# A change to a kernel

A Trainium2 kernel in Tile for eight cores. Each change is traced through the code before it is run; then its result is given, and at the end why.

## The inputs

From the reference program:

~~~python
kernel_name = 'mk_decoder_preln_d1_seqx_r4_683c66'
~~~

The reference program's inputs, by name, type and shape, before any split over the cores:

~~~text
x: bfloat16 [32, 128, 256]
ctx_1024: bfloat16 [32, 128, 256]
L0_attn_Wq: bfloat16 [256, 256]
L0_attn_bq: bfloat16 [256]
L0_attn_Wk: bfloat16 [256, 256]
L0_attn_bk: bfloat16 [256]
L0_attn_Wv: bfloat16 [256, 256]
L0_attn_bv: bfloat16 [256]
L0_attn_Wo: bfloat16 [256, 256]
L0_attn_bo: bfloat16 [256]
L0_xattn_Wq: bfloat16 [256, 256]
L0_xattn_Wk: bfloat16 [256, 256]
L0_xattn_Wv: bfloat16 [256, 256]
L0_ffn_w1_w: bfloat16 [1024, 256]
L0_ffn_w1_s: bfloat16 [1024]
L0_ffn_w2_w: bfloat16 [1024, 256]
L0_ffn_w2_s: bfloat16 [1024]
L0_ffn_h1_w: bfloat16 [1024, 1024]
L0_ffn_h1_s: bfloat16 [1024]
L0_ffn_h2_w: bfloat16 [1024, 1024]
L0_ffn_h2_s: bfloat16 [1024]
L0_ffn_w3_w: bfloat16 [256, 1024]
L0_ffn_w3_s: bfloat16 [256]
~~~

## The kernel

This version passes the check below. Parts that the changes do not touch are left out, as marked.

~~~python
from contextlib import ExitStack
from concourse import mybir
F32 = mybir.dt.float32
BF16 = mybir.dt.bfloat16
ACT = mybir.ActivationFunctionType
ALU = mybir.AluOpType
AX = mybir.AxisListType
ENG = mybir.EngineType
# ... lines 9 to 14 stand in the diff
    return {
        "x": (EIGHT, None, None),
        "ctx_1024": (EIGHT, None, None),
        "L0_ffn_w1_w": rows,
        "L0_ffn_w2_w": rows,
        "L0_ffn_h1_w": rows,
        "L0_ffn_h2_w": rows,
        "L0_ffn_w3_w": rows,
        "L0_ffn_w1_s": vec,
        "L0_ffn_w2_s": vec,
        "L0_ffn_h1_s": vec,
        "L0_ffn_h2_s": vec,
# ... lines 27 to 67 stand in the diff
        self.kind, self.dtype = kind, dtype
        self.rels, self.slot, self.t = 0, None, None
    def __getitem__(self, k):
        return self.t[k]
class Op:
    def __init__(self, eng, cost, fn, deps, acq, rel, table, rows):
        self.eng, self.cost, self.fn, self.deps = eng, cost, fn, deps
        self.acq, self.rel, self.table, self.rows = acq, rel, table, rows
        self.end, self.weight = None, 0.8 if rows else 1.0
# ... lines 77 to 90 left out
class Plan:
    KINDS = {"mm": (0, 1, 2, 3), "f": (2, 3, 0, 1), "s": (4, 5, 6, 7)}
    def __init__(self, idle):
        self.ops = []
        self.idle = idle
    def op(self, eng, cost, fn, deps=(), acq=(), rel=(), table=None, rows=False):
        o = Op(eng, cost, fn, [d for d in deps if d is not None], list(acq), list(rel), table, rows)
        for b in o.rel:
# ... lines 99 to 104 stand in the diff
        return o
    def order(self, sequence):
        free = {e: 0.0 for e in ("PE", "ACT", "DVE", "POOL", "WIRE")}
        slot_free = [0.0] * 8
        table, rows = "exp", False
        s_left = sum(1 for o in self.ops if any(b.kind == "s" for b in o.acq))
        out, clock = [], Clock()
        for i in sequence:
            o = self.ops[i]
            t, pick = max(free[o.eng], self.after(o)), []
            for b in o.acq:
# ... lines 116 to 120 left out
            if o.eng == "PE":
# ... lines 122 to 132 left out
                rows = o.rows
            if o.table and o.table != table:
                cost += 1283
                table = o.table
# ... lines 137 to 150 left out
    def after(o):
        t = 0.0
        for d in o.deps:
            if d.eng != o.eng:
                t = max(t, d.end + (0 if d.eng == "X" else 350 if d.eng == "WIRE" or o.eng == "WIRE" else 190))
            elif o.eng not in ("PE", "WIRE"):
                t = max(t, d.end + 125)
        return t
def kernel(tc, ins, outs):
    nc = tc.nc
    pe, dve, act, pool, sp = nc.tensor, nc.vector, nc.scalar, nc.gpsimd, nc.sync
    out = outs[0]
    zeros = {}
    def idle(slot, n):
        t = pp.tile([128, 512], F32, name="idle", tag=f"p{slot}", bufs=1)
# ... lines 166 to 172 stand in the diff
        pp = stack.enter_context(tc.psum_pool(name="ps", bufs=1))
        def single(shape, dtype, name):
            return cp.tile(shape, dtype, name=name)
        def psum(b):
            n = 512 if b.dtype == F32 else 1024
            b.t = pp.tile([128, n], b.dtype, name=f"ps{b.slot}", tag=f"p{b.slot}", bufs=1)
        class Buf:
            def __init__(self, shape, dtype, name, bufs):
                self.args = (shape, dtype, name, bufs)
                self.t = None
            def __getitem__(self, k):
                if self.t is None:
                    shape, dtype, name, bufs = self.args
                    self.t = wp.tile(shape, dtype, name=name, bufs=bufs)
                return self.t[k]
        ident = single([128, 128], BF16, "ident")
        pool.memset(ident[:], 0.0)
        pool.affine_select(out=ident[:], in_=ident[:], compare_op=ALU.not_equal, fill=1.0,
                           base=0, pattern=[[-1, 128]], channel_multiplier=1)
# ... lines 192 to 198 left out
        ones = single([128, 128], BF16, "ones")
# ... lines 200 to 205 left out
        wnat, nat, came = {}, {}, {}
        def load_w(eng, n, t):
            wnat[n] = single([128, 2, 256], BF16, n)
            eng.dma_start(out=wnat[n][:], in_=ins["L0_" + n].rearrange("(m p) i -> p m i", p=128))
            came[n] = plan.at(t)
        def load_ffn(eng, n, p, when):
            t = single([p, ins["L0_ffn_" + n + "_w"].shape[1]], BF16, n + "n")
            s = single([p, 1], BF16, n + "s")
            eng.dma_start(out=t[:], in_=ins["L0_ffn_" + n + "_w"][:, :])
            eng.dma_start(out=s[:], in_=ins["L0_ffn_" + n + "_s"][:].unsqueeze(1))
            nat[n] = (t, s)
# ... lines 217 to 223 stand in the diff
        came["x"] = [plan.at(2270)] + [plan.at(4300)] * 3
        bo = single([128, 256], BF16, "bo")
        for i, n in enumerate(("bq", "bk", "bv")):
            (sp, act)[i % 2].dma_start(out=bias[0:1, i, :], in_=ins["L0_attn_" + n][:].unsqueeze(0))
        came["bias"] = plan.at(5000)
        act.activation(out=warm[:], in_=halfneg[:], func=ACT.Exp)
        sp.dma_start(out=ctx_bf[:], in_=ins["ctx_1024"].rearrange("b s d -> s b d"))
        came["ctx"] = plan.at(6500)
        sp.dma_start(out=bo[:], in_=ins["L0_attn_bo"][:].unsqueeze(0).broadcast_to([128, 256]))
        bv = single([128, 256], BF16, "bv")
        sp.dma_start(out=bv[:], in_=ins["L0_attn_bv"][:].unsqueeze(0).broadcast_to([128, 256]))
        came["bo"] = plan.at(7900)
        load_w(sp, "xattn_Wk", 7000)
        load_ffn(sp, "w1", 128, 8000)
        load_ffn(sp, "w2", 128, 8500)
        load_w(sp, "xattn_Wv", 8800)
        load_w(sp, "attn_Wo", 9300)
        load_w(sp, "xattn_Wq", 9800)
        load_ffn(sp, "h1", 128, 10500)
        load_ffn(sp, "h2", 128, 11500)
        load_ffn(sp, "w3", 32, 12500)
        par = single([128, 2], F32, "par")
# ... lines 246 to 255 stand in the diff
                               base=0, pattern=[[-32, 4], [-16, 2], [-1, 16]], channel_multiplier=1)
        def mk_par():
            dve.tensor_reduce(out=par[:], in_=band[:].rearrange("p j a d -> p a j d"), axis=AX.XY, op=ALU.add)
            dve.tensor_scalar(out=parq[:], in0=par[:], scalar1=0.25, scalar2=None, op0=ALU.mult)
        def mk_causal():
            pool.memset(causal[:], 1.0)
            pool.affine_select(out=causal[:], in_=causal[:], compare_op=ALU.is_ge, fill=0.0,
                               base=0, pattern=[[0, 4], [1, 128]], channel_multiplier=-1)
# ... lines 264 to 287 stand in the diff
                cost = (n / 1.92 if half else n / 0.96) + 66
                return op("DVE", cost, lambda: dve.tensor_copy(out=dst(), in_=src()), deps, rel=rel)
            return op("ACT", n / 1.2 + 51, lambda: act.copy(out=dst(), in_=src()), deps, rel=rel)
        def flat(t):
            return t.rearrange("p a b -> p (a b)")
        def prep(n, key):
            wT[n] = single([128, 2, 256], BF16, n + "T")
            b = Bank("mm", BF16)
            def mm():
                psum(b)
                for kb in range(2):
                    for mb in range(2):
                        c = kb * 256 + mb * 128
                        pe.transpose(b[:, c : c + 128], wnat[n][:, mb, kb * 128 : kb * 128 + 128], ident[:])
            t = op("PE", 264, mm, [came[n]], acq=[b])
            wready[n] = evac(key, 512, lambda: flat(wT[n][:]), lambda: b[:, 0:512], [t], [b], True)
        fm = single([128, 2, 2, 128], BF16, "w12_mine")
        fa = single([128, 8, 2, 2, 128], BF16, "w12_all")
        h1m = single([128, 8, 128], BF16, "h1_mine")
        h1a = single([128, 8, 8, 128], BF16, "h1_all")
        h2m = single([128, 8, 128], BF16, "h2_mine")
# ... lines 309 to 327 stand in the diff
            inc = cc.remote_dma_broadcast_einops(d, s, remote_sem=cc.sems[i], repeat="R p f -> S p R f")
            cc.wait_inc(cc.sems[i], inc, acquire=[d])
# ... lines 330 to 342 stand in the diff
                srcs = [scaled("w1", 0.5), scaled("w2")]
                def mm():
                    psum(b)
                    for w, (o, _) in enumerate(srcs):
                        for kb in range(2):
                            c = (w * 2 + kb) * 128
                            pe.transpose(b[:, c : c + 128], o[:, kb * 128 : kb * 128 + 128], ident[:])
                cols, dst = 512, shared[0][1]
            else:
# ... lines 352 to 354 left out
                def mm():
# ... lines 356 to 363 left out
        x2 = single([128, NB, 256], F32, "x2")
        kT = single([128, NB, 2, 2, 128], BF16, "kT")
# ... lines 366 to 368 left out
        def layernorm(src, deps, cost=323):
# ... lines 370 to 390 left out
        def flip(src, ready, dst, key):
            b = Bank("mm", BF16)
            def mm():
# ... lines 394 to 398 left out
        def tok_major(ps, xT, w, bi=None):
# ... lines 400 to 402 left out
            if bi is not None:
                pe.matmul(ps[:, 0:256], lhsT=ones[:], rhs=bias[:, bi, :], start=False, stop=True)
        def chan_major(ps, col, xT, w, bi=None):
            for mb in range(2):
                dst = ps[:, col + mb * 128 : col + mb * 128 + 128]
                for kb in range(2):
                    pe.matmul(dst, lhsT=w(kb, mb), rhs=xT[:, kb, :],
                              start=(kb == 0), stop=(kb == 1 and bi is None))
                if bi is not None:
                    pe.matmul(dst, lhsT=bias[:, bi, mb * 128 : mb * 128 + 128], rhs=ones[:], start=False, stop=True)
# ... lines 413 to 419 stand in the diff
                psum(bk)
                chan_major(bk, 0, cT, plain("xattn_Wk"))
            def even():
                (dve.tensor_scalar_mul if ("kT", b) in ON_DVE else act.mul)(flat(kT[:, b, 0]), bk[:, 0:256], 0.25)
            def odd():
                if ("kT1", b) in ON_DVE:
                    dve.tensor_scalar(out=flat(kT[:, b, 1]), in0=bk[:, 0:256], scalar1=parq[:, 1:2], scalar2=None, op0=ALU.mult)
                else:
                    act.mul(out=flat(kT[:, b, 1]), in_=bk[:, 0:256], mul=parq[:, 1:2])
# ... lines 429 to 439 left out
        def pv(pts, ready, extra, v):
            o = Bank("mm")
            def mm(j, first):
                def fn():
                    if first:
                        psum(o)
                    for blk in range(2):
                        for pr in range(2):
                            h, c = blk * 8 + j * 2 + pr, (blk * 2 + pr) * 128
                            pe.matmul(o[:, h * 17 : h * 17 + 17], lhsT=pts[j][:, c : c + 128],
                                      rhs=v[:, h, :], start=True, stop=True)
                return fn
            ts = []
            for i, j in enumerate(ready):
                ts.append(op("PE", 86, mm(j, i == 0), [ready[j], extra] + ts[-1:], acq=[o] if i == 0 else ()))
                ts[-1].weight = 0.42
            return o, ts[-1]
        def hv(o):
# ... lines 458 to 469 stand in the diff
            def vadd(eng, src):
                return lambda: eng.tensor_tensor(out=v1[b][:, :, 0:16], in0=heads(src()), in1=heads(bv[:]), op=ALU.add)
            ph = []
            for blks in [(0,), (1,)] if b in SPLIT else [(0, 1)]:
                n, q = len(blks), Bank("mm")
                part = slice(blks[0], 4, 1 if n == 2 else 2)
                qpart = slice(blks[0], blks[0] + n)
                def mqk(q=q, blks=blks):
                    psum(q)
                    for i, (w, bi) in enumerate((("attn_Wq", 0), ("attn_Wk", 1))):
# ... lines 480 to 485 left out
                def ex(q=q, n=n, part=part):
                    act.activation(out=e[:, part, :], in_=q[:, 0 : n * 256].rearrange("p (a b) -> p a b", b=128),
                                   func=ACT.Exp, bias=minus[:])
# ... lines 489 to 504 left out
            if V_BIAS[b] == "e":
                vr = evac(("v1", b), 256, lambda: v1[b][:, :, 0:16], lambda: heads(sv[:, 0:256]), [t, c_ones], [sv])
            elif V_BIAS[b] == "v":
                vr = op("DVE", 335, vadd(dve, lambda: sv[:, 0:256]), [t, c_ones, came["bo"]], rel=[sv])
            else:
                vb = Buf([128, 256], BF16, "vb", 2)
                vr = evac(("v1", b), 256, lambda: vb[:], lambda: sv[:, 0:256], [t], [sv])
                vr = op("POOL", 623, vadd(pool, lambda: vb[:]), [vr, c_ones, came["bo"]])
            sb = [Bank("s") for j in range(4)]
            def ms(blk):
                def fn():
                    for p in range(2):
                        for j in range(4):
                            if blk == 0 and p == 0:
                                psum(sb[j])
                            g = slice(32 * j, 32 * j + (32 if p else 16))
                            c = (blk * 2 + p) * 128
                            pe.matmul(sb[j][:, c : c + 128], lhsT=qk[g, 2 + blk, :],
                                      rhs=qm[g, blk, :] if p else qk[g, blk, :], start=True, stop=True)
# ... lines 524 to 526 left out
            pts = [Buf([128, 4, 128], BF16, "pt", 12) for j in range(4)]
# ... lines 528 to 533 left out
            def on_pool(j):
                return lambda: pool.affine_select(out=pts[j][:], in_=pts[j][:], compare_op=ALU.is_ge, fill=0.0,
                                                  base=0, pattern=[[0, 4], [1, 128]], channel_multiplier=-1)
            done = {}
            for how in "pds":
                for j in range(4):
# ... lines 540 to 545 left out
                    if how == "p":
                        done[j] = op("POOL", 579, on_pool(j), [c])
                    else:
                        done[j] = op("DVE", 335, on_sbuf(j), [c, c_causal])
            ranks = sorted(range(4), key=lambda j: "dps".index(MASKS[b][j]))
            done = {j: done[j] for j in ranks}
            class Flat:
                def __init__(self, p):
                    self.p = p
                def __getitem__(self, k):
                    return flat(self.p[:])[k]
# ... lines 557 to 563 stand in the diff
                dve.reciprocal(out=rec[:], in_=den[:])
            def norm():
                dve.tensor_tensor(out=heads(ao[:]), in0=hv(o)[:, :, 0:16],
                                  in1=rec[:].broadcast_to([128, 16, 16]), op=ALU.mult)
# ... lines 568 to 574 stand in the diff
                psum(w)
                tok_major(w, aT, "attn_Wo")
            xr = op("POOL", 623, lambda: pool.tensor_tensor(out=x1[:, b, :], in0=x_bf[:, b, :], in1=bo[:], op=ALU.add),
                    [r, came["bo"]])
# ... lines 579 to 667 stand in the diff
                g = Buf([128, 2, 128], F32, "g", 3)
                t = Buf([128, 2, 128], F32, "t", 3)
                def mm():
                    psum(ps)
                    for i in range(2):
                        for w in range(2):
                            c = (w * 2 + i) * 128
                            for kb in range(2):
                                pe.matmul(ps[:, c : c + 128], lhsT=fa[:, m0 + i, w, kb, :], rhs=x3T[:, b, kb, :],
# ... lines 677 to 694 left out
            def layer(wa, src, deps, dst, there):
                done = []
                for m0 in (0, 4):
                    ps = Bank("f")
                    def mm(k0, ps=ps, m0=m0):
                        def fn():
                            if k0 == 0:
                                psum(ps)
                            for i in range(4):
                                for kb in (k0, k0 + 1):
                                    pe.matmul(ps[:, i * 128 : i * 128 + 128], lhsT=wa[:, m0 + i, kb, :], rhs=src[:, kb, :],
                                              start=(kb == 0 and i == 0), stop=(kb == 7 and i == 3))
                        return fn
                    def gelu(ps=ps, m0=m0):
                        act.activation(out=flat(dst[:, m0 : m0 + 4, :]), in_=ps[:], func=ACT.Gelu)
                    t = None
                    for i in range(4):
                        t = op("PE", 528, mm(2 * i), [t, deps[i], there], acq=[ps] if i == 0 else ())
                    done.append(op("ACT", 478, gelu, [t], rel=[ps], table="gelu"))
                return [done[0], done[0], done[1], done[1]]
# ... lines 715 to 722 stand in the diff
                        if k0 == 0:
                            psum(ps)
                        for kb in range(k0, k1):
                            pe.matmul(ps[:, 0 : c1 - c0], lhsT=hC[:, kb, :], rhs=w3a[:, c0 // 32 : c1 // 32, kb, :],
# ... lines 727 to 743 stand in the diff
        prep("attn_Wo", "Wo")
        prep("xattn_Wk", "xWk")
        prep("xattn_Wv", "xWv")
        prep("xattn_Wq", "xWq")
        for i in range(4):
            ffn_weight(i)
# ... lines 750 to 758 stand in the diff
~~~

## The check

Each version is built for the chip and then run in the instruction-level simulator with its race detector on. The run must end, and the outputs must be finite and agree with the reference within bounds. A version can fail by a data race, a semaphore race, a deadlock, NaN or inf, wrong values, a read of memory that it has not written, or a refusal by the build. The simulator fills memory that was never written with NaN and refuses most reads of bytes that still belong to an earlier tile. Tile gives a tile its slot at its first write; tiles of one tag take their slots in the order in which the code first writes them, while other ready work may be reordered; a deadlock over slots is found when the kernel is built.

## Change 1, to the kernel above

~~~diff
--- before.py
+++ after.py
@@ -9,6 +9,8 @@
 GROUPS = [list(range(8))]
 EIGHT = ("core_a", "core_b", "hbm")
 NB = 4
+CARRY = 2
+LOW, HIGH = 1e-20, 1e20
 def input_shard_spec():
     rows = (EIGHT, None)
     vec = (EIGHT,)
@@ -27,41 +29,37 @@
         "L0_ffn_w3_s": vec,
     }
 ON_DVE = {
-    ("aT", 2), ("cT", 0), ("kT", 2), ("kT1", 3), ("nmT", 0), ("nmT", 2), ("nmT", 3), ("q2", 2), ("xT2", 0),
-    ("xT2", 1), "Wo", "Wq", "xWk", "xWq",
+    ("aT", 0), ("aT", 3), ("cT", 0), ("fw", 3), ("q2", 2), ("xT2", 1), ("xT2", 2), ("xT2", 3), "Wv",
 }
-MASKS = ["ddps", "dppp", "dppp", "dppp"]
-X2_POOL = {0, 3}
-GATE_POOL = {(0, 0), (0, 2), (1, 0), (1, 2), (2, 0), (2, 2), (3, 0), (3, 2)}
+MASKS = ["ddds", "dddp", "dddp", "dddp"]
+X2_POOL = {3}
+GATE_POOL = {(0, 0), (1, 0), (2, 0), (3, 0)}
 V_BIAS = ["e", "p", "e", "p"]
-ODD_ACT = {0, 2, 3}
-HALVES = {0}
+ODD_ACT = {0, 1, 3}
 SPLIT = {0}
 SEQUENCE = [
-    0, 2, 1, 52, 3, 53, 10, 9, 54, 12, 55, 11, 14, 13, 56, 137, 15, 57, 138, 58, 139, 294, 140, 59, 216, 63, 295,
-    60, 217, 67, 141, 64, 296, 218, 61, 142, 68, 219, 65, 209, 62, 18, 8, 66, 143, 130, 220, 69, 210, 70, 19, 144,
-    131, 74, 86, 71, 148, 75, 73, 72, 45, 20, 149, 76, 145, 4, 77, 46, 78, 79, 80, 24, 21, 47, 81, 82, 48, 16, 83,
-    7, 49, 17, 84, 247, 50, 146, 85, 132, 51, 6, 87, 133, 147, 22, 134, 88, 221, 297, 151, 222, 152, 89, 214, 150,
-    153, 90, 227, 91, 23, 155, 223, 92, 159, 157, 154, 93, 211, 228, 25, 156, 215, 212, 94, 213, 26, 95, 158, 40,
-    160, 96, 27, 30, 169, 161, 162, 163, 97, 41, 164, 28, 165, 98, 5, 42, 99, 166, 287, 29, 224, 101, 43, 167, 31,
-    168, 100, 288, 170, 32, 298, 104, 171, 326, 102, 108, 299, 103, 289, 33, 300, 109, 105, 290, 34, 305, 172, 107,
-    110, 112, 111, 306, 173, 106, 113, 174, 291, 307, 301, 114, 35, 175, 225, 115, 116, 117, 118, 176, 119, 226,
-    135, 120, 177, 136, 121, 229, 302, 230, 178, 292, 122, 237, 231, 179, 36, 235, 123, 232, 233, 124, 125, 303,
-    180, 126, 293, 44, 181, 234, 304, 182, 127, 238, 239, 37, 185, 236, 240, 128, 186, 241, 129, 38, 184, 366, 39,
-    183, 376, 369, 367, 242, 187, 377, 243, 189, 188, 244, 190, 378, 245, 368, 194, 371, 246, 370, 379, 192, 248,
-    380, 191, 249, 384, 372, 250, 374, 373, 389, 193, 251, 375, 252, 381, 195, 196, 308, 309, 382, 197, 253, 312,
-    198, 316, 385, 310, 254, 386, 313, 199, 314, 383, 390, 311, 200, 255, 387, 315, 201, 256, 317, 202, 318, 319,
-    388, 320, 257, 203, 321, 391, 204, 322, 258, 205, 392, 323, 206, 259, 260, 393, 324, 264, 207, 394, 325, 208,
-    263, 395, 262, 409, 327, 261, 410, 423, 412, 328, 396, 411, 424, 419, 425, 413, 265, 426, 397, 420, 266, 427,
-    421, 398, 329, 414, 330, 422, 267, 415, 331, 268, 417, 332, 432, 416, 272, 333, 418, 399, 400, 433, 271, 401,
-    269, 334, 434, 270, 335, 435, 273, 274, 275, 436, 276, 402, 277, 278, 428, 279, 336, 429, 280, 337, 430, 281,
-    403, 282, 283, 338, 431, 339, 404, 284, 341, 442, 443, 340, 444, 342, 445, 343, 405, 446, 344, 285, 346, 345,
-    286, 406, 347, 452, 407, 348, 408, 466, 457, 462, 453, 455, 437, 454, 349, 438, 456, 458, 463, 439, 459, 351,
-    464, 475, 460, 465, 467, 440, 461, 350, 468, 470, 441, 469, 471, 472, 476, 477, 473, 352, 353, 354, 474, 355,
-    478, 356, 357, 480, 479, 358, 481, 482, 359, 485, 360, 361, 486, 362, 487, 363, 488, 364, 483, 489, 447, 365,
-    484, 495, 509, 496, 498, 505, 497, 510, 500, 499, 511, 506, 448, 507, 501, 503, 518, 508, 512, 513, 502, 449,
-    490, 504, 491, 450, 519, 492, 451, 514, 493, 515, 516, 494, 520, 517, 521, 523, 522, 528, 529, 530, 524, 525,
-    526, 531, 527, 532, 533, 538, 534, 539, 535, 540, 536, 541, 537, 542,
+    4, 0, 2, 1, 47, 3, 48, 49, 5, 50, 7, 6, 9, 51, 8, 118, 52, 53, 119, 120, 186, 54, 121, 10, 58, 187, 55, 62, 122,
+    59, 188, 56, 123, 63, 189, 60, 124, 40, 246, 57, 190, 13, 61, 111, 41, 64, 14, 253, 65, 125, 148, 67, 112, 69,
+    191, 80, 68, 129, 192, 126, 215, 70, 193, 66, 247, 130, 127, 179, 194, 71, 131, 72, 73, 74, 25, 17, 128, 75,
+    254, 180, 76, 195, 132, 18, 133, 15, 134, 138, 113, 11, 16, 77, 135, 12, 255, 137, 184, 256, 78, 114, 26, 115,
+    79, 136, 185, 81, 27, 251, 82, 139, 140, 141, 142, 83, 197, 252, 143, 28, 45, 84, 144, 198, 85, 42, 196, 29, 46,
+    86, 20, 116, 145, 43, 199, 44, 19, 200, 87, 146, 201, 21, 203, 88, 89, 202, 204, 22, 90, 205, 91, 206, 23, 207,
+    147, 35, 117, 92, 257, 149, 30, 93, 283, 36, 150, 208, 209, 95, 258, 210, 151, 97, 94, 37, 152, 96, 211, 38,
+    153, 98, 99, 212, 248, 154, 259, 24, 100, 249, 213, 101, 260, 214, 102, 250, 103, 264, 261, 31, 104, 265, 216,
+    105, 32, 106, 262, 181, 107, 155, 39, 263, 108, 33, 266, 156, 183, 157, 109, 182, 267, 217, 268, 110, 158, 34,
+    269, 272, 315, 159, 271, 270, 320, 318, 316, 273, 324, 321, 274, 317, 275, 325, 276, 160, 322, 319, 328, 323,
+    162, 326, 277, 332, 329, 327, 163, 333, 330, 161, 278, 331, 334, 164, 279, 165, 280, 166, 335, 218, 281, 337,
+    219, 336, 220, 282, 221, 167, 168, 284, 169, 338, 285, 339, 286, 170, 340, 287, 288, 342, 222, 341, 289, 171,
+    347, 172, 348, 173, 174, 290, 343, 175, 344, 176, 223, 291, 345, 224, 292, 225, 346, 177, 349, 226, 178, 350,
+    362, 351, 357, 363, 366, 364, 358, 360, 370, 365, 367, 359, 227, 371, 368, 352, 361, 231, 372, 369, 353, 373,
+    374, 354, 375, 355, 228, 376, 356, 229, 377, 230, 232, 293, 378, 233, 234, 235, 379, 236, 237, 380, 238, 381,
+    294, 239, 382, 240, 241, 295, 383, 242, 389, 296, 243, 390, 244, 384, 385, 245, 297, 386, 299, 300, 399, 298,
+    412, 400, 404, 401, 413, 402, 301, 391, 414, 405, 403, 415, 408, 406, 302, 303, 421, 409, 407, 410, 392, 304,
+    411, 387, 393, 314, 416, 305, 417, 306, 422, 388, 307, 423, 308, 309, 394, 310, 424, 311, 395, 425, 312, 418,
+    396, 313, 419, 397, 398, 449, 420, 453, 450, 431, 451, 454, 432, 455, 433, 456, 452, 457, 426, 458, 444, 459,
+    434, 460, 445, 447, 427, 446, 435, 428, 448, 429, 461, 430, 462, 466, 467, 463, 464, 436, 465, 468, 469, 476,
+    470, 477, 437, 471, 438, 472, 439, 473, 440, 474, 478, 475, 479, 441, 481, 480, 486, 442, 443, 482, 487, 483,
+    488, 484, 489, 485, 490,
 ]
 class Bank:
     def __init__(self, kind, dtype=F32):
@@ -99,6 +97,16 @@
             b.rels += 1
         self.ops.append(o)
         return o
+    def replay(self):
+        free = list(range(8))
+        for o in self.ops:
+            for b in o.acq:
+                b.slot = free.pop(0)
+            o.fn()
+            for b in o.rel:
+                b.rels -= 1
+                if b.rels == 0:
+                    free.append(b.slot)
     def at(self, t):
         o = Op("X", 0, None, [], [], [], None, False)
         o.end = t
@@ -166,7 +174,9 @@
         for _ in range(n):
             pe.matmul(t[:, 0:128], lhsT=zeros["w"][:], rhs=zeros["w"][:], start=True, stop=True)
     plan = Plan(idle)
-    op = plan.op
+    into = [plan]
+    def op(*a, **k):
+        return into[-1].op(*a, **k)
     with ExitStack() as stack:
         cp = stack.enter_context(tc.sbuf_pool(name="const", bufs=1))
         wp = stack.enter_context(tc.sbuf_pool(name="work", bufs=2))
@@ -217,7 +227,7 @@
             came[n] = plan.at(when)
         xv = ins["x"].rearrange("b s d -> s b d")
         sp.dma_start(out=x_bf[:, 0, :], in_=xv[:, 0, :])
-        load_w(act, "attn_Wq", 2750)
+        load_w(act, "attn_Wq", 2970)
         load_w(sp, "attn_Wk", 3150)
         load_w(act, "attn_Wv", 3700)
         sp.dma_start(out=x_bf[:, 1:, :], in_=xv[:, 1:, :])
@@ -246,10 +256,9 @@
         parq = single([128, 2], F32, "parq")
         band = single([128, 4, 2, 16], F32, "band")
         causal = single([128, 4, 128], BF16, "causal")
-        esel = single([128, 4, 128], BF16, "esel")
         v1 = [single([128, 16, 17], BF16, f"v1_{b}") for b in range(NB)]
         v2 = [single([128, 16, 17], BF16, f"v2_{b}") for b in range(NB)]
-        negm = [single([128, 4, 32], BF16, f"negm{i}") for i in range(2 * NB)]
+        recs = single([128, NB, 16], F32, "recs")
         def mk_band():
             pool.memset(band[:], 0.0)
             pool.affine_select(out=band[:], in_=band[:], compare_op=ALU.not_equal, fill=1.0,
@@ -264,24 +273,11 @@
         def mk_ones():
             for t in v1 + v2:
                 pool.memset(t[:, :, 16:17], 1.0)
-        def mk_sel(j):
-            def f():
-                if j == 0:
-                    pool.memset(esel[:], 0.0)
-                pool.affine_select(out=esel[:], in_=esel[:], compare_op=ALU.not_equal, fill=1.0,
-                                   base=-32 * j, pattern=[[-1, 4], [0, 128]], channel_multiplier=1)
-            return f
-        def mk_negm():
-            for b in range(NB):
-                for t in negm[2 * b : 2 * b + (2 if b in HALVES else 1)]:
-                    pool.memset(t[:], 0.0)
+            pool.memset(y[CARRY][:, 256:], 0.0)
         c_band = op("POOL", 1057, mk_band)
         c_par = op("DVE", 399, mk_par, [c_band])
         c_causal = op("POOL", 1165, mk_causal)
-        c_ones = op("POOL", 568, mk_ones, [c_causal])
-        c_sel = [op("POOL", 1165, mk_sel(0), [plan.at(7000)])]
-        c_sel += [op("POOL", 579, mk_sel(j), c_sel[:]) for j in range(1, 4)]
-        c_negm = op("POOL", 540 + 135 * len(HALVES), mk_negm, [plan.at(7000)])
+        c_ones = op("POOL", 640, mk_ones, [c_causal])
         wT, wready = {}, {}
         def evac(key, n, dst, src, deps, rel, half=False):
             if key in ON_DVE:
@@ -309,19 +305,22 @@
         h2a = single([128, 8, 8, 128], BF16, "h2_all")
         w3m = single([128, 8, 32], BF16, "w3_mine")
         w3a = single([128, 8, 8, 32], BF16, "w3_all")
-        y = single([128, NB, 256], BF16, "y")
-        every = [single([128, 8, 256], BF16, f"every{b}") for b in range(NB)]
+        wide = [272 if b == CARRY else 256 for b in range(NB)]
+        y = [single([128, wide[b]], BF16, f"y{b}") for b in range(NB)]
+        every = [single([128, 8, wide[b]], BF16, f"every{b}") for b in range(NB)]
+        afresh = [single([128, 8, 256], BF16, f"afresh{b}") for b in range(NB)]
         shared = [
             (fa[:].rearrange("p r a b c -> p r (a b c)"), fm[:].rearrange("p a b c -> p (a b c)")),
             (h1a[:].rearrange("p r a b -> p r (a b)"), flat(h1m[:])),
             (h2a[:].rearrange("p r a b -> p r (a b)"), flat(h2m[:])),
             (w3a[:].rearrange("p r a b -> p r (a b)"), flat(w3m[:])),
-        ] + [(every[b][:], y[:, b, :]) for b in range(NB - 1)]
-        shared += [(every[NB - 1][:, :, 128 * i : 128 * i + 128], y[:, NB - 1, 128 * i : 128 * i + 128]) for i in range(2)]
+        ] + [(every[b][:], y[b][:]) for b in range(NB - 1)]
+        shared += [(every[NB - 1][:, :, 128 * i : 128 * i + 128], y[NB - 1][:, 128 * i : 128 * i + 128]) for i in range(2)]
+        shared += [(afresh[b][:], y[b][:, 0:256]) for b in range(NB)]
         link, landed = {}, []
         def open_link():
             link["cc"] = stack.enter_context(
-                tc.collective(replica_groups=GROUPS, shared_outs=[d for d, _ in shared], sems=len(shared)))
+                tc.collective(replica_groups=GROUPS, shared_outs=[d for d, _ in shared], sems=len(shared) - 3))
         def send(i):
             cc = link["cc"]
             d, s = shared[i]
@@ -330,13 +329,12 @@
         c_link = op("POOL", 200, open_link)
         def scaled(n, extra=None):
             t, s = nat[n]
-            o = single(list(t.shape), BF16, n + "sc")
             def f():
                 if extra is None:
-                    dve.tensor_scalar(out=o[:], in0=t[:], scalar1=s[:], scalar2=None, op0=ALU.mult)
+                    dve.tensor_scalar(out=t[:], in0=t[:], scalar1=s[:], scalar2=None, op0=ALU.mult)
                 else:
-                    dve.tensor_scalar(out=o[:], in0=t[:], scalar1=s[:], scalar2=extra, op0=ALU.mult, op1=ALU.mult)
-            return o, op("DVE", 129 + t.shape[1] * 0.261, f, [came[n]])
+                    dve.tensor_scalar(out=t[:], in0=t[:], scalar1=s[:], scalar2=extra, op0=ALU.mult, op1=ALU.mult)
+            return t, op("DVE", 129 + t.shape[1] * 0.261, f, [came[n]])
         def ffn_weight(i):
             b = Bank("mm", BF16)
             if i == 0:
@@ -413,7 +411,7 @@
         def plain(n):
             return lambda kb, mb: wT[n][:, kb, mb * 128 : mb * 128 + 128]
         def ctx_side(b):
-            cT = Buf([128, 2, 128], BF16, "cT", 3)
+            cT = Buf([128, 2, 128], BF16, "cT", 4)
             f = flip(ctx_bf[:, b, :], [came["ctx"]], lambda: flat(cT[:]), ("cT", b))
             bk, bv = Bank("mm"), Bank("mm")
             def mk():
@@ -458,12 +456,12 @@
             return o[:, 0:272].rearrange("p (h e) -> p h e", e=17)
         def attn1(b):
             xn, r = layernorm(x_bf[:, b, :], [came["x"][b]], 256)
-            xT = Buf([128, 2, 128], BF16, "xT", 4)
+            xT = Buf([128, 2, 128], BF16, "xT", 6)
             f = flip(xn, [r], lambda: flat(xT[:]), ("xT1", b))
             sv = Bank("mm")
             e = Buf([128, 4, 128], BF16, "e", 2)
-            qk = Buf([128, 4, 128], BF16, "qk", 3)
-            qm = Buf([128, 2, 128], BF16, "qm", 3)
+            qk = Buf([128, 4, 128], BF16, "qk", 4)
+            qm = Buf([128, 2, 128], BF16, "qm", 4)
             def mv():
                 psum(sv)
                 tok_major(sv, xT, "attn_Wv", 2 if V_BIAS[b] == "e" else None)
@@ -557,7 +555,7 @@
             o, t = pv([Flat(p) for p in pts], done, vr, v1[b])
             den = Buf([128, 16, 1], F32, "den", 2)
             rec = Buf([128, 16, 1], F32, "rec", 2)
-            ao = Buf([128, 256], BF16, "ao", 3)
+            ao = Buf([128, 256], BF16, "ao", 4)
             def floor():
                 dve.tensor_scalar(out=den[:], in0=hv(o)[:, :, 16:17], scalar1=1e-6, scalar2=None, op0=ALU.add)
             def inv():
@@ -568,7 +566,7 @@
             n = op("DVE", 81, floor, [t])
             n = op("DVE", 169, inv, [n])
             n = op("DVE", 335, norm, [n], rel=[o])
-            aT = Buf([128, 2, 128], BF16, "aT", 3)
+            aT = Buf([128, 2, 128], BF16, "aT", 4)
             f = flip(ao, [n], lambda: flat(aT[:]), ("aT", b))
             w = Bank("mm")
             def mo():
@@ -579,89 +577,107 @@
             t = op("PE", 264, mo, [f, wready["attn_Wo"]], acq=[w])
             return op("DVE", 335, lambda: dve.tensor_tensor(out=x1[:, b, :], in0=w[:, 0:256], in1=x1[:, b, :], op=ALU.add),
                       [t, xr], rel=[w])
-        def attn2(b, ready, kr, vr):
+        summed = []
+        def plain_scores(b, q, deps):
+            ab = [Bank("s") for j in range(4)]
+            pts = [Buf([128, 512], BF16, "pt2", 8) for j in range(4)]
+            def scores():
+                for s in range(4):
+                    for j in range(4):
+                        if s == 0:
+                            psum(ab[j])
+                        g = slice(32 * j, 32 * j + (32 if s % 2 else 16))
+                        pe.matmul(ab[j][:, s * 128 : s * 128 + 128], lhsT=kT[g, b, s % 2, s // 2, :],
+                                  rhs=q[g, s // 2, :], start=True, stop=True)
+            def ex(j):
+                return lambda: act.activation(out=pts[j][:], in_=ab[j][:], func=ACT.Exp)
+            u = op("PE", 264, scores, deps, acq=ab, rows=True)
+            return pts, {j: op("ACT", 478, ex(j), [u], rel=[ab[j]], table="exp") for j in range(4)}
+        def shifted_scores(esel, negm):
+            def f(b, q, deps):
+                sb = [Bank("s") for j in range(4)]
+                def ml(blk):
+                    def fn():
+                        for p in range(2):
+                            for j in range(4):
+                                if blk == 0 and p == 0:
+                                    psum(sb[j])
+                                g = slice(32 * j, 32 * j + (32 if p else 16))
+                                c = (blk * 2 + p) * 128
+                                pe.matmul(sb[j][:, c : c + 128], lhsT=q[g, blk, :], rhs=kT[g, b, p, blk, :], start=True, stop=True)
+                    return fn
+                t = op("PE", 132, ml(0), deps, acq=sb, rows=True)
+                t = op("PE", 132, ml(1), [t], rows=True)
+                ab = [Bank("s") for j in range(4)]
+                pts = [Buf([128, 512], BF16, "pt2", 8) for j in range(4)]
+                def cross(js, nm):
+                    rows = slice(32 * js[0], 32 * js[-1] + 32)
+                    def mx(j):
+                        return lambda: dve.tensor_reduce(out=nm[:, j, 0:4], in_=sb[j][:].rearrange("p (s k) -> p s k", s=4),
+                                                         axis=AX.X, op=ALU.max, negate=True)
+                    tb = Bank("mm", BF16)
+                    nmT = Buf([128, 128], BF16, "nmT", 3)
+                    def mt():
+                        psum(tb)
+                        pe.transpose(tb[:, 0:128], flat(nm[:]), ident[:])
+                    def scores():
+                        for s in range(4):
+                            for j in js:
+                                if s == 0:
+                                    psum(ab[j])
+                                g = slice(32 * j, 32 * j + (32 if s % 2 else 16))
+                                pe.matmul(ab[j][:, s * 128 : s * 128 + 128], lhsT=kT[g, b, s % 2, s // 2, :],
+                                          rhs=q[g, s // 2, :], start=(s == 0), stop=False)
+                    def shift():
+                        for s in range(4):
+                            for j in js:
+                                g = slice(32 * j, 32 * j + 32)
+                                pe.matmul(ab[j][:, s * 128 : s * 128 + 128], lhsT=esel[g, s, :], rhs=nmT[g, :],
+                                          start=False, stop=(s == 3))
+                    def ex(j):
+                        return lambda: act.activation(out=pts[j][:], in_=ab[j][:], func=ACT.Exp)
+                    m = [op("DVE", 598, mx(j), [t], rel=[sb[j]]) for j in js]
+                    u = op("PE", 66, mt, m, acq=[tb])
+                    nr = evac(("nmT", b), 128, lambda: nmT[rows, :], lambda: tb[rows, 0:128], [u], [tb], True)
+                    u = op("PE", 264, scores, m, acq=[ab[j] for j in js], rows=True)
+                    u = op("PE", 264, shift, [u, nr], rows=True)
+                    return {j: op("ACT", 478, ex(j), [u], rel=[ab[j]], table="exp") for j in js}
+                return pts, cross((0, 1, 2, 3), negm)
+            return f
+        def attn2(b, ready, kr, vr, scores):
             xn, r = layernorm(x1[:, b, :], [ready])
-            xT = Buf([128, 2, 128], BF16, "xT", 4)
+            xT = Buf([128, 2, 128], BF16, "xT", 6)
             f = flip(xn, [r], lambda: flat(xT[:]), ("xT2", b))
             qb = Bank("mm")
-            q = Buf([128, 2, 128], BF16, "q2", 3)
+            q = Buf([128, 2, 128], BF16, "q2", 4)
             def mq():
                 psum(qb)
                 chan_major(qb, 0, xT, plain("xattn_Wq"))
             t = op("PE", 264, mq, [f, wready["xattn_Wq"]], acq=[qb])
             qr = evac(("q2", b), 256, lambda: flat(q[:]), lambda: qb[:, 0:256], [t], [qb])
-            sb = [Bank("s") for j in range(4)]
-            def ml(blk):
-                def fn():
-                    for p in range(2):
-                        for j in range(4):
-                            if blk == 0 and p == 0:
-                                psum(sb[j])
-                            g = slice(32 * j, 32 * j + (32 if p else 16))
-                            c = (blk * 2 + p) * 128
-                            pe.matmul(sb[j][:, c : c + 128], lhsT=q[g, blk, :], rhs=kT[g, b, p, blk, :], start=True, stop=True)
-                return fn
-            t = op("PE", 132, ml(0), [qr] + kr, acq=sb, rows=True)
-            t = op("PE", 132, ml(1), [t], rows=True)
-            parts = [(0, 1), (2, 3)] if b in HALVES else [(0, 1, 2, 3)]
-            ab = [Bank("s") for j in range(4)]
-            pts = [Buf([128, 512], BF16, "pt2", 12) for j in range(4)]
-            def cross(js, nm):
-                rows = slice(32 * js[0], 32 * js[-1] + 32)
-                def mx(j):
-                    return lambda: dve.tensor_reduce(out=nm[:, j, 0:4], in_=sb[j][:].rearrange("p (s k) -> p s k", s=4),
-                                                     axis=AX.X, op=ALU.max, negate=True)
-                tb = Bank("mm", BF16)
-                nmT = Buf([128, 128], BF16, "nmT", 3)
-                def mt():
-                    psum(tb)
-                    pe.transpose(tb[:, 0:128], flat(nm[:]), ident[:])
-                def scores():
-                    for s in range(4):
-                        for j in js:
-                            if s == 0:
-                                psum(ab[j])
-                            g = slice(32 * j, 32 * j + (32 if s % 2 else 16))
-                            pe.matmul(ab[j][:, s * 128 : s * 128 + 128], lhsT=kT[g, b, s % 2, s // 2, :],
-                                      rhs=q[g, s // 2, :], start=(s == 0), stop=False)
-                def shift():
-                    for s in range(4):
-                        for j in js:
-                            g = slice(32 * j, 32 * j + 32)
-                            pe.matmul(ab[j][:, s * 128 : s * 128 + 128], lhsT=esel[g, s, :], rhs=nmT[g, :],
-                                      start=False, stop=(s == 3))
-                def ex(j):
-                    return lambda: act.activation(out=pts[j][:], in_=ab[j][:], func=ACT.Exp)
-                m = [op("DVE", 598, mx(j), [t, c_negm], rel=[sb[j]]) for j in js]
-                u = op("PE", 66, mt, m, acq=[tb])
-                nr = evac(("nmT", b), 128, lambda: nmT[rows, :], lambda: tb[rows, 0:128], [u], [tb], True)
-                u = op("PE", 264, scores, m, acq=[ab[j] for j in js], rows=True)
-                u = op("PE", 264, shift, [u, nr] + c_sel, rows=True)
-                return {j: op("ACT", 478, ex(j), [u], rel=[ab[j]], table="exp") for j in js}
-            done = {}
-            for i, js in enumerate(parts):
-                done.update(cross(js, negm[b * 2 + i]))
+            pts, done = scores(b, q, [qr] + kr)
             o, t = pv(pts, done, vr, v2[b])
-            rec = Buf([128, 16, 1], F32, "rec", 2)
+            rec = recs[:, b, :].unsqueeze(2)
             ao = Buf([128, 256], F32, "ao2", 2)
             def inv():
-                dve.reciprocal(out=rec[:], in_=hv(o)[:, :, 16:17])
+                dve.reciprocal(out=rec, in_=hv(o)[:, :, 16:17])
             def norm():
                 dve.tensor_tensor(out=heads(ao[:]), in0=hv(o)[:, :, 0:16],
-                                  in1=rec[:].broadcast_to([128, 16, 16]), op=ALU.mult)
+                                  in1=rec.broadcast_to([128, 16, 16]), op=ALU.mult)
             def add():
                 eng = pool if b in X2_POOL else dve
                 eng.tensor_tensor(out=x2[:, b, :], in0=ao[:], in1=x1[:, b, :], op=ALU.add)
             n = op("DVE", 165, inv, [t])
+            summed.append(n)
             n = op("DVE", 335, norm, [n], rel=[o])
             n = (op("POOL", 650, add, [n]) if b in X2_POOL
                  else op("DVE", 335, add, [n]))
             xn, r = layernorm(x2[:, b, :], [n])
             return flip(xn, [r], lambda: flat(x3T[:, b]), ("x3T", b))
         outv = out.rearrange("(r b) s d -> b s r d", r=8)
-        def ffn(b, ready):
-            hA = single([128, 8, 128], BF16, f"hA{b}")
-            hB = single([128, 8, 128], BF16, f"hB{b}")
+        hidden = [[single([128, 8, 128], BF16, f"h{n}{b}") for n in "AB"] for b in range(2)]
+        def ffn(b, ready, yb, last, sent):
+            hA, hB = hidden[b % 2]
             hC = hA
             def silu(m0):
                 ps = Bank("f")
@@ -715,8 +731,7 @@
             d = [silu(m0) for m0 in range(0, 8, 2)]
             d = layer(h1a, hA, d, hB, landed[1])
             d = layer(h2a, hB, d, hC, landed[2])
-            g = None
-            for i, (c0, c1) in enumerate([(0, 128), (128, 256)] if b == NB - 1 else [(0, 256)]):
+            for i, (c0, c1) in enumerate(last):
                 ps = Bank("f")
                 def mm(k0, k1, ps=ps, c0=c0, c1=c1):
                     def fn():
@@ -727,17 +742,34 @@
                                       start=(kb == 0), stop=(kb == 7))
                     return fn
                 def add(ps=ps, c0=c0, c1=c1):
-                    dve.tensor_tensor(out=y[:, b, c0:c1], in0=ps[:, 0 : c1 - c0], in1=x2[:, b, c0:c1], op=ALU.add)
-                def give(i=i, c0=c0, c1=c1):
-                    send(4 + b + i)
-                    if c1 == 256:
-                        sp.dma_start(out=outv[b], in_=every[b][:])
+                    dve.tensor_tensor(out=yb[:, c0:c1], in0=ps[:, 0 : c1 - c0], in1=x2[:, b, c0:c1], op=ALU.add)
                 n = c1 - c0
                 t = op("PE", n * 2.06, mm(0, 4), [d[0], landed[3]], acq=[ps])
                 t = op("PE", n * 2.06, mm(4, 8), [t, d[2]])
-                t = op("DVE", 66 + n / 0.96, add, [t], rel=[ps])
-                g = op("POOL", 100, give, [t, g])
-                op("WIRE", n * 5.69, lambda: None, [g])
+                sent(i, n, op("DVE", 66 + n / 0.96, add, [t], rel=[ps]))
+        unsafe = {}
+        def check():
+            low = wp.tile([128, NB, 16], F32, name="low", bufs=1)
+            both = wp.tile([128, NB, 16], F32, name="both", bufs=1)
+            dve.tensor_scalar(out=flat(low[:]), in0=flat(recs[:]), scalar1=LOW, scalar2=None, op0=ALU.is_ge)
+            dve.scalar_tensor_tensor(out=flat(both[:]), in0=flat(recs[:]), scalar=HIGH, in1=flat(low[:]),
+                                     op0=ALU.is_le, op1=ALU.mult)
+            dve.tensor_reduce(out=y[CARRY][:, 256:257], in_=flat(both[:]), axis=AX.X, op=ALU.min)
+        def verdict(arrived):
+            ok = Buf([128, 1], BF16, "ok", 1)
+            ps = Bank("f")
+            safe = single([1, 1], mybir.dt.int32, "safe")
+            def least():
+                dve.tensor_reduce(out=ok[:], in_=every[CARRY][:, :, 256], axis=AX.X, op=ALU.min)
+            def total():
+                psum(ps)
+                pe.matmul(ps[0:1, 0:1], lhsT=ok[:], rhs=ones[:, 0:1], start=True, stop=True)
+            def keep():
+                dve.tensor_copy(out=safe[:], in_=ps[0:1, 0:1])
+            t = op("DVE", 75, least, [arrived])
+            t = op("PE", 66, total, [t], acq=[ps])
+            op("DVE", 66, keep, [t], rel=[ps])
+            unsafe["tokens"] = safe
         prep("attn_Wq", "Wq")
         prep("attn_Wk", "Wk")
         prep("attn_Wv", "Wv")
@@ -750,9 +782,45 @@
         x3 = []
         for b in range(NB):
             kr, vr = ctx_side(b)
-            x3.append(attn2(b, attn1(b), kr, vr))
+            x3.append(attn2(b, attn1(b), kr, vr, plain_scores))
+        checked = op("DVE", 350, check, summed[:])
+        def leave(b):
+            before = []
+            def sent(i, n, t):
+                def give():
+                    send(4 + b + i)
+                    if b < NB - 1 or i == 1:
+                        sp.dma_start(out=outv[b], in_=every[b][:, :, 0:256])
+                g = op("POOL", 100, give, [t] + before[-1:] + ([checked] if b == CARRY else []))
+                before.append(g)
+                w = op("WIRE", n * 5.69, lambda: None, [g])
+                w
+                if b == CARRY:
+                    verdict(w)
+            return sent
         for b in range(NB):
-            ffn(b, x3[b])
+            ffn(b, x3[b], y[b], [(0, 128), (128, 256)] if b == NB - 1 else [(0, 256)], leave(b))
         with tc.manual_schedule(engines={ENG.PE, ENG.Activation, ENG.DVE, ENG.Pool}):
             for issue in plan.order(SEQUENCE):
                 issue()
+        safe = nc.values_load(unsafe["tokens"][:], min_val=0, max_val=128)
+        with tc.If(safe < 128):
+            esel = single([128, 4, 128], BF16, "esel")
+            negm = single([128, 4, 32], BF16, "negm")
+            pool.memset(esel[:], 0.0)
+            for j in range(4):
+                pool.affine_select(out=esel[:], in_=esel[:], compare_op=ALU.not_equal, fill=1.0,
+                                   base=-32 * j, pattern=[[-1, 4], [0, 128]], channel_multiplier=1)
+            pool.memset(negm[:], 0.0)
+            again = Plan(idle)
+            into.append(again)
+            for b in range(NB):
+                r = attn2(b, None, [], None, shifted_scores(esel, negm))
+                ffn(b, r, y[b], [(0, 256)], lambda i, n, t: None)
+            again.replay()
+            cc = link["cc"]
+            inc = sum(cc.remote_dma_broadcast_einops(d, t, remote_sem=cc.sems[-1], repeat="R p f -> S p R f")
+                      for d, t in shared[-NB:])
+            cc.wait_inc(cc.sems[-1], inc, acquire=[t[:] for t in afresh])
+            for b in range(NB):
+                sp.dma_start(out=outv[b], in_=afresh[b][:])
~~~

### Trace

**Step 1. The hunks in order.**
- Constants: `CARRY = 2`, `LOW`, `HIGH`. `HALVES` goes, and the placement sets and `SEQUENCE` (now ids 0 to 490) are replaced.
- `Plan.replay` hands out eight PSUM slots in creation order. `op` now goes to `into[-1]`.
- `esel` and the `negm` list leave the main path. `recs` [128,4,16] F32 arrives, and `mk_ones` also clears `y[CARRY][:, 256:]`.
- - `y` becomes per-batch tiles, and `y` and `every` are 272 wide for batch 2. `afresh` adds four tiles, and `sems=len(shared) - 3`.
- `scaled` works in place. Bufs: cT 4, xT 6, qk/qm/ao/aT/q2 4, `pt2` 8.
- `plain_scores` drops the max shift; `shifted_scores` keeps it. Hidden tiles are shared by `b % 2`.
- `check`, `verdict`, `values_load` and a `tc.If` rerun are added.

**Step 2. Do the semaphore indices fit?** `shared` holds 4 + 3 + 2 + 4 = 13 entries, so there are 10 semaphores. `send(4 + b + i)` uses 4, 5, 6, then 7 and 8 for batch 3. Weights use 0 to 3. The rerun uses `cc.sems[-1]`, which is 9. Each index belongs to one use; four transfers share number 9, but the wait takes their whole sum.

**Step 3. Operation ids, needed to test the new sequence.** Counting back from 490, ffn3 has 17 silu operations (one extra for `(3, 0)`), 20 layer operations and 10 at the end: 444 to 490. ffn2 has 45, with three for `verdict`: 399 to 443. ffn1 is 357 to 398, ffn0 is 315 to 356, and `checked` is 314. Contexts occupy 40–46, 111–117, 179–185 and 246–252, so batch 3 runs from 253 to 313.

A first guess of three operations per layernorm would make 306 batch 3's `inv`, which the sequence issues after 314: a use before its producer. Batch 2 tests the guess: it would make 231 an exponential and 229 its scores, yet 231 stands before 229. The guess is therefore wrong. Five operations per layernorm give scores 227, exponentials 228–231 and pv 232–235, agreeing with `227 … 231 … 228 … 229, 377, 230, 232`.

For batch 3 this gives scores 295, exponentials 296–299, pv 300–303, `inv` 304, norm 305. The list has `304, 411, 387, 393, 314`, so all four `summed` entries precede `check`.

**Step 4. Can ffn2 overwrite hidden tiles ffn0 still reads?** `hidden[b % 2]` gives both the same pair. Tile orders accesses in issue order, so the list must put ffn0's last read first. That read is 353 (`353, 373, 374, 354`); ffn2 opens at 399, much later. For ffn1 the last read is 395, and ffn3's first operation is 449, after `395, 425, 312, 418, 396, 313, 419, 397, 398`. Old contents are consumed in both cases.

**Step 5. Slot deadlock.** `pt2` has 8 slots and four are taken per batch; batch 2's exponentials (228–231) need batch 0's pv, which ends below 111 in the list's early part, and batch 3's need batch 1's pv, below 179. Tags with four slots serve four users in the main pass, those inside `layernorm` apart. `xT` has eight users on six slots; the last two are attn2 of batches 2 and 3, long after attn1 of batches 0 and 1. Tags `g` and `t` hold 3 with four silus per ffn. In ffn1, 362–365 finishes before the fourth silu's first later operation, 371 (`370, 365, 367, 359, 227, 371`). In ffn3, 449–452 finishes before 445. ffn0 retires 319 before 328, and ffn2 retires 415 before 409. No cycle shows. PSUM choices inside `order` are left out.

**Step 6. The unshifted scores.** Each of four banks receives four 128-column matmuls with `start=True, stop=True`, all from row group j. The Trainium skill's PSUM page says a first-matmul flag clears bits, not data, over the bank, so the earlier columns survive, and nothing accumulates afterwards. Different row groups write different banks. Could `Exp` overflow? Shifted and unshifted ratios agree mathematically; only scores of large magnitude would break, and the inputs are printed by name, type and shape, without values. `recs` outside 1e-20 to 1e20 triggers the rerun.

**Step 7. The flag's path.** `mk_ones` writes columns 256–271 of `y[2]`, then `check` writes column 256; the pool `give` for batch 2 lists `checked` as a dependency, and 314 precedes 439. So the 272-wide transfer reads only written bytes: columns 0–255 come from `add`. `low` and `both` are filled in full before being read. The two comparisons multiply 1 by 1, and the minimum is exact in BF16; a minimum accumulates nothing.

`least` reads `every[CARRY][:, :, 256]`, [128,8], after 440, behind `acquire=[d]`. Does DVE blocking there stall the peers? Each core issues its batch 2 send (439) before its own 441, so no core waits on something its peer holds behind the same wait. `total` sums 128 ones into `ps[0:1, 0:1]`, giving 128.0, and DVE casts that to int32. A [128,1] stationary and [128,1] moving operand are legal. All eight cores see the same eight flags, so they branch alike.

**Step 8. In-place scaling.** `out=t, in0=t` overlap exactly, element on element; the halves that two-port mode splits do not collide, unlike a partial overlap. `came[n]` is only a time; Tile's tracking orders the DMA before DVE. The transposes read `t` after the returned operation.

**Step 9. The rerun's construction.** Even if not taken, it is built. Are slots enough in `replay`? `ml(0)` takes four, four stay free; the four `mx` release theirs; `tb` takes one and returns it at `evac`; `ab` takes four. `pop(0)` never meets an empty list there. `None` dependencies are filtered by `op`. `nmT` keys are absent from `ON_DVE`, so ACT copies. `negm` and `esel` are cleared inside the branch before use. `sent` is a lambda returning None, so no stray send occurs. Not executing it leaves semaphore 9 untouched on both sides.

**Step 10. Space.** `afresh` adds 16 KiB and `every` and `y` a few hundred bytes; halved hidden tiles return 8 KiB, and `pt2`, `scaled`, `negm` and `esel` return more. Growth is small.

**Step 11. Weighing.** No step leaves a printed fault. The riskiest new access is `least` reading the remote flag column; `cc.wait_inc(cc.sems[i], inc, acquire=[d])` together with the `checked` dependency closes it. Remaining doubt lies in builder behaviour around `values_load` and a collective inside the branch, and in the input range. The forecast is that the version will pass.

Verdict before the run: it passes the check (chance of passing: 76 in 100).

### Result

The version passed the check.

## Why change 1 passed

A near version deadlocked:

~~~text
concourse.bass_interp.DeadlockException: Deadlock detected!
Tile cT_488 (needed by I-489, InstTensorCopy from kernel.py::286) is waiting for a slot of tag 'cT' (without tag= or offset=, a tile's tag is its name) of pool 'work' (bufs=3); all of that tag's slots are held by cT_368, cT_409, cT_447.
Tile ps3_518 (needed by I-519, InstMatmult from kernel.py::297) is waiting for a slot of tag 'p3' of pool 'ps' (bufs=1); all of that tag's slots are held by ps3_453.
If the tiles on a line above must be live at the same time, raise bufs= for their tag or give some of them another tag.
[cut]
~~~

From that version to this one:

~~~diff
--- before.py
+++ after.py
@@ -412,5 +412,5 @@
             return lambda kb, mb: wT[n][:, kb, mb * 128 : mb * 128 + 128]
         def ctx_side(b):
-            cT = Buf([128, 2, 128], BF16, "cT", 3)
+            cT = Buf([128, 2, 128], BF16, "cT", 4)
             f = flip(ctx_bf[:, b, :], [came["ctx"]], lambda: flat(cT[:]), ("cT", b))
             bk, bv = Bank("mm"), Bank("mm")
@@ -457,10 +457,10 @@
         def attn1(b):
             xn, r = layernorm(x_bf[:, b, :], [came["x"][b]], 256)
-            xT = Buf([128, 2, 128], BF16, "xT", 4)
+            xT = Buf([128, 2, 128], BF16, "xT", 6)
             f = flip(xn, [r], lambda: flat(xT[:]), ("xT1", b))
             sv = Bank("mm")
             e = Buf([128, 4, 128], BF16, "e", 2)
-            qk = Buf([128, 4, 128], BF16, "qk", 3)
-            qm = Buf([128, 2, 128], BF16, "qm", 3)
+            qk = Buf([128, 4, 128], BF16, "qk", 4)
+            qm = Buf([128, 2, 128], BF16, "qm", 4)
             def mv():
                 psum(sv)
@@ -556,5 +556,5 @@
             den = Buf([128, 16, 1], F32, "den", 2)
             rec = Buf([128, 16, 1], F32, "rec", 2)
-            ao = Buf([128, 256], BF16, "ao", 3)
+            ao = Buf([128, 256], BF16, "ao", 4)
             def floor():
                 dve.tensor_scalar(out=den[:], in0=hv(o)[:, :, 16:17], scalar1=1e-6, scalar2=None, op0=ALU.add)
@@ -567,5 +567,5 @@
             n = op("DVE", 169, inv, [n])
             n = op("DVE", 335, norm, [n], rel=[o])
-            aT = Buf([128, 2, 128], BF16, "aT", 3)
+            aT = Buf([128, 2, 128], BF16, "aT", 4)
             f = flip(ao, [n], lambda: flat(aT[:]), ("aT", b))
             w = Bank("mm")
@@ -647,8 +647,8 @@
         def attn2(b, ready, kr, vr, scores):
             xn, r = layernorm(x1[:, b, :], [ready])
-            xT = Buf([128, 2, 128], BF16, "xT", 4)
+            xT = Buf([128, 2, 128], BF16, "xT", 6)
             f = flip(xn, [r], lambda: flat(xT[:]), ("xT2", b))
             qb = Bank("mm")
-            q = Buf([128, 2, 128], BF16, "q2", 3)
+            q = Buf([128, 2, 128], BF16, "q2", 4)
             def mq():
                 psum(qb)
~~~

Every `cT` gets its own slot. `ctx_side` is built four times, and the new `SEQUENCE` writes all four tiles before any is read. By id, the contexts start at 40, 111, 179 and 246, so the `cT` evacuations are 41, 112, 180 and 247. The list has `111, 41`, then `67, 112`, `66, 247` and `254, 180`. The first printed reader, `mk`, has ids 42, 113, 181 and 248. Of these 113 comes first, after 180, and batch 0's 42 comes later still.

With three slots, 180 must wait for a full release. It is an ACT copy, since only `("cT", 0)` is in `ON_DVE`, and ACT's order is fixed by `manual_schedule`. The release needs PE to go on. PE, however, stops at a `prep` transpose that needs `p3`. Likely this is 15 or 11, and `ps3_453` likely waits for an evacuation at or behind 180 on ACT; the message names no ids. Its two lines, `cT` with `bufs=3` and `p3`, close the circle. `Buf([128, 2, 128], BF16, "cT", 4)` removes the first wait.

The earlier kernel also had 3. Its old `SEQUENCE` placed batch 0's 47 and 50 before the fourth evacuation, 288. The rule, from the check's own text and the message: a tag's next tile waits at its first write until a slot is free.

On a chip. No chip run of this version is shown, and a pass in the simulator leaves that open.

The trace in hindsight. The forecast was right. Step 5 decided it: "Tags with four slots serve four users in the main pass" covers `cT`, though by count alone, without finding that 180 precedes every reader.

Step 10 is false in "`pt2`, `scaled`, `negm` and `esel` return more": `esel` returns nothing, since the branch still allocates `single([128, 4, 128], BF16, "esel")`, 1,024 bytes per partition.

Step 9 is false in "Not executing it leaves semaphore 9 untouched on both sides": when only one side of a branch announces a count, the join raises the semaphore on the other side to the same total.

The other ids and counts recompute. The extra silu operation, the five-operation layernorm and the place of `mk` in each context rest on left-out lines and inference from the list, as do the PSUM choices in `order`.

The pass settles that `values_load` and the collective inside `tc.If` build. Whether the branch was taken is not shown, so the pass does not settle that unshifted scores serve these inputs; a rerun on other inputs is not run.

To carry over. When a hand-written issue order is replaced, walk each pool tag through the new list and count, at each tile's first write, that tile and the earlier ones whose last use is still to come; if they exceed `bufs`, check whether an engine can still advance to one of those last uses.
